# A change to a kernel

A Trainium2 kernel in raw Bass. Each change is traced through the code before it is run; then its result is given, and at the end why.

## The inputs

From the reference program:

~~~python
kernel_name = 'mk_flamingo_gated_d1_seqx_r8_a8e2fe'
~~~

The reference program's inputs, by name, type and shape:

~~~text
x: float32 [4, 256, 256]
ctx_2048: float32 [4, 256, 256]
g_xattn: float32 [1]
g_ffn: float32 [1]
L0_xattn_ln_w: float32 [256]
L0_xattn_ln_b: float32 [256]
L0_xattn_wq: float32 [2048, 256]
L0_xattn_wq_scale: float32 []
L0_xattn_q_in_scale: float32 [256]
L0_xattn_wqx: float32 [2048, 256]
L0_xattn_wqx_scale: float32 []
L0_xattn_qx_in_scale: float32 [256]
L0_xattn_wk: float32 [1024, 256]
L0_xattn_wk_scale: float32 []
L0_xattn_k_in_scale: float32 [256]
L0_xattn_wv: float32 [1024, 256]
L0_xattn_wv_scale: float32 []
L0_xattn_v_in_scale: float32 [256]
L0_xattn_w_kv_x: float32 [2048, 256]
L0_xattn_qln_w: float32 [128]
L0_xattn_qln_b: float32 [128]
L0_xattn_kln_w: float32 [128]
L0_xattn_kln_b: float32 [128]
L0_xattn_qxln_w: float32 [128]
L0_xattn_qxln_b: float32 [128]
L0_xattn_kxln_w: float32 [128]
L0_xattn_kxln_b: float32 [128]
L0_xattn_wproj: float32 [256, 4096]
L0_xattn_proj_w_scale: float32 []
L0_xattn_proj_in_scale: float32 []
L0_xattn_proj_smooth: float32 [4096]
L0_ffn_gate_w: float32 [64, 256]
L0_ffn_gate_up_proj: float32 [64, 256, 192]
L0_ffn_down_proj: float32 [64, 96, 256]
L0_ffn_shared_gate_w: float32 [192, 256]
L0_ffn_shared_up_w: float32 [192, 256]
L0_ffn_shared_down_w: float32 [256, 192]
~~~

## The kernel

This version passes the check below. Parts that the changes do not touch are left out, as marked.

~~~python
import concourse.bass as bass
from concourse import mybir
from contextlib import ExitStack
def flamingo_kernel(nc: bass.Bass, t: dict, out: bass.AP):
    F32 = mybir.dt.float32
    F32R = mybir.dt.float32r
    BF16 = mybir.dt.bfloat16
    U16 = mybir.dt.uint16
    ALU = mybir.AluOpType
    ACT = mybir.ActivationFunctionType
    AX = mybir.AxisListType
    P = 128
    NB, SEQ, H = t["x"].shape
    D = t["L0_xattn_qln_w"].shape[0]
    G = t["L0_xattn_wk"].shape[0] // D
    HPG = t["L0_xattn_wq"].shape[0] // D // G
    T = NB * SEQ
    NT = T // P
    TPB = SEQ // P
# ... lines 20 to 22 left out
    E, _, I2 = t["L0_ffn_gate_up_proj"].shape
    I = I2 // 2
    SI = t["L0_ffn_shared_gate_w"].shape[0]
    K = 6
    CAP = 64
    NPAIR = E // 2
# ... lines 29 to 38 left out
    with ctx:
        def sb(name, shape, dt=F32, of=attn_mem):
            return of.enter_context(nc.sbuf_tensor(name, shape, dt))
        def sem(name):
            return ctx.enter_context(nc.semaphore(name))
        ident = sb("ident", [P, P], of=ctx)
        minus_half = sb("minus_half", [P, 16], of=ctx)
        scal = sb("scal", [P, 8], of=ctx)
# ... lines 47 to 50 left out
        gate = sb("gate", [P, 4], of=ctx)
# ... lines 52 to 105 left out
        aux_ps = attn_mem.enter_context(nc.psum_tensor("aux_ps", [P, 2, 512], F32))
        attn_mem.close()
        def sm(name, shape, dt=F32):
            return sb(name, shape, dt, of=ctx)
# ... lines 110 to 119 left out
        sguT = sm("sguT", [P, HC, 2 * SI])
        sdT = sm("sdT", [SI // 2, 2, H])
        sg_act = sm("sg_act", [P, 2, SI])
        s_up = sm("s_up", [P, 2, SI])
        s_act = sm("s_act", [P, 2, SI])
        s_actT = sm("s_actT", [SI // 2, 2, 2, P])
        lsh = sm("lsh", [P, NT, E])
# ... lines 127 to 136 stand in the diff
        tok_slot = sm("tok_slot", [P, NPAIR])
        idx_all = sm("idx_all", [P, NPAIR], mybir.dt.uint32)
        idx_cur = sm("idx_cur", [P, RING], mybir.dt.uint32)
        zero_row = sm("zero_row", [1, XW])
        gx = sm("gx", [P, RING, XW])
        gxT = sm("gxT", [P, 2, HC, P])
        w_slot = sm("w_slot", [P, 2])
# ... lines 144 to 150 left out
        work_ps = ctx.enter_context(nc.psum_tensor("work_ps", [P, 4, 512], F32))
        vec_loaded = sem("vec_loaded")
        scal_loaded = sem("scal_loaded")
        x_loaded = [sem(f"x_loaded{b}") for b in range(NB)]
# ... lines 155 to 179 left out
        aux_free = [sem("aux_free0"), sem("aux_free1")]
# ... lines 181 to 188 left out
        qk_hi_ready = {x: sem(f"qk_hi_ready_{x}") for x in ("TQ", "TX", "TKs", "TKx")}
        qk_lo_ready = {x: sem(f"qk_lo_ready_{x}") for x in ("TQ", "TX", "TKs", "TKx")}
# ... lines 191 to 200 left out
        gate_ready = sem("gate_ready")
# ... lines 202 to 206 left out
        f_const_ready = sem("f_const_ready")
        f_var_ready = sem("f_var_ready")
        f_rstd_ready = sem("f_rstd_ready")
# ... lines 210 to 212 left out
        fillers_ready = sem("fillers_ready")
        fT_filled = sem("fT_filled")
        fT_ready = sem("fT_ready")
        logits_done = sem("logits_done")
        lsh_ready = sem("lsh_ready")
        lexp_ready = sem("lexp_ready")
# ... lines 219 to 225 stand in the diff
        rows_stored = sem("rows_stored")
        shared_up_done = sem("shared_up_done")
        shared_silu_ready = sem("shared_silu_ready")
        shared_act_ready = sem("shared_act_ready")
        shared_T_filled = sem("shared_T_filled")
        shared_T_ready = sem("shared_T_ready")
# ... lines 232 to 247 left out
        NSUB = G * NB
        NU = NSUB // 2
        MAXLAG = 2
# ... lines 251 to 257 left out
        def sub(a):
            return Sub(a) if 0 <= a < NSUB else None
        def kv_at(i):
            n, t = (i + 1) // 2, 1 - i % 2
            return (n, t) if n < NU else None
        def kv_seq(n, t):
            return 0 if (n, t) == (0, 0) else 4 * n + 2 * t - 1
        def q_seq(a):
            return min(2 * a + 2, 2 * NSUB - 1)
# ... lines 267 to 276 left out
        def all_fills():
            names = [("KV", c, x, 0) for c, x in KV_ORDER] + [("WQ", 0, 0), ("WQ", 1, 0)]
            for i in range(NSUB + MAXLAG):
                s0, s1, s2 = sub(i), sub(i - 1), sub(i - 2)
# ... lines 281 to 293 left out
        class Fill:
            def __init__(self, *name):
                i = FILL_AT[name]
                self.bank, self.filled, self.free, self.drained = i % 2, i + 1, i // 2, i // 2 + 1
        def wait(eng, s, value):
            if not (isinstance(value, int) and value <= 0):
                eng.wait_ge(s, value)
# ... lines 301 to 316 left out
        def _(sp):
# ... lines 318 to 364 left out
            for j in range(G // 2):
# ... lines 366 to 373 left out
                sp.wait_ge(aux_filled, Fill("WQ", 1, 2 * j + 1).filled)
# ... lines 375 to 383 left out
                sp.wait_ge(aux_filled, Fill("WP", 1, 2 * j).filled)
                load_wp(2 * j + 1)
                sp.wait_ge(aux_filled, Fill("WP", 1, 2 * j + 1).filled)
                if j + 1 < G // 2:
                    load_wp(2 * j + 2)
            sp.wait_ge(qk_normed, 2 * NSUB)
            for u in range(2, RING):
                load_pair(u, u)
            sp.wait_ge(f_const_ready, 1)
            sp.dma_start(rows_dram[T:T + 1, :], zero_row[:, :]).then_inc(rows_stored, 16)
            sp.wait_ge(fillers_ready, 1)
            sp.wait_ge(scores_ready, 2)
            sp.dma_start(rows_dram[0:T, :].rearrange("(n p) w -> p n w", p=P), xs[:, :, :]).then_inc(rows_stored, 16)
# ... lines 397 to 404 left out
            sp.wait_ge(out_stored, 16 * (NT // 2))
        @block.gpsimd
        def _(pool):
            nc.gpsimd.memset(vec_rows[:, :], 0.0).then_inc(rows_clear, 1)
            nc.gpsimd.memset(ident[:, :], 0.0).then_inc(memset_done, 1)
# ... lines 410 to 412 left out
            for m, fill in ((ident, 1.0), (center, 1.0 - 1.0 / D)):
                nc.gpsimd.affine_select(out=m[:, :], in_=m[:, :], compare_op=ALU.not_equal, fill=fill,
                                        base=0, pattern=[[-1, P]], channel_multiplier=1).then_inc(const_ready, 1)
# ... lines 416 to 421 left out
            def quant_sub(b):
                pool.wait_ge(z_ready, b + 1)
                nc.gpsimd.tensor_tensor(xq[:, b, :, :, :].rearrange("p a c k -> p (a c) k"), q_y[b % 2], q_mg[b % 2],
                                        ALU.subtract).then_inc(xq_ready, 1)
# ... lines 426 to 429 left out
            def rstd_of(seq, last, w):
                at = slice(0, 4) if w == 4 else slice(4, 12)
                pool.wait_ge(ss_ready, seq + 1)
                pool.sem_inc(pool_turn, 1)
# ... lines 434 to 436 left out
                wait(pool, qk_normed, last + 1)
# ... lines 438 to 443 left out
            def p_norm(s, r):
                pool.wait_ge(rsum_ready, s.m + (r + 1))
                pool.sem_inc(pool_turn, 1)
# ... lines 447 to 450 left out
            def round_cat(s, ty):
                pool.wait_ge(magic_ready, s.a * 2 + (ty + 1))
                nc.gpsimd.tensor_tensor(yc_bf[:, ty, :], yc_bf[:, ty, :], mg_bf[:, ty, :], ALU.add
                                        ).then_inc(catq_ready, 1)
                pool.wait_ge(catq_ready, s.a * 4 + (2 * ty + 1))
                nc.gpsimd.tensor_tensor(catq[:, s.gi, ty * HPG:(ty + 1) * HPG, :].rearrange("p a b -> p (a b)"),
                                        yc_bf[:, ty, :], mg_bf[:, ty, :], ALU.subtract).then_inc(catq_ready, 1)
            def f_pow(b):
                pool.wait_ge(f_var_ready, b + 1)
                nt = slice(TPB * b, TPB * (b + 1))
                nc.gpsimd.tensor_tensor(f_rstd[:, nt], f_mv[:, nt, 1], minus_half[:, 0:TPB], ALU.pow
                                        ).then_inc(f_rstd_ready, 1)
            rstd_kv(0, 0)
# ... lines 464 to 473 stand in the diff
                    quant_sub(2)
                if s1:
                    p_norm(s1, 0)
                    p_norm(s1, 1)
                if s2:
                    round_cat(s2, 1)
                if s0:
# ... lines 481 to 486 left out
                if i == NSUB - 3:
                    f_pow(0)
                if i == NSUB - 1:
                    f_pow(1)
                if i == NSUB:
                    pool.wait_ge(qk_normed, 2 * NSUB)
                    nc.gpsimd.memset(xs[:, :, H + E:], -1.0).then_inc(fillers_ready, 1)
# ... lines 494 to 500 stand in the diff
            nc.gpsimd.affine_select(out=pick[:, :, :], in_=pick[:, :, :], compare_op=ALU.not_equal, fill=1.0,
                                    base=0, pattern=[[-1, 2], [-2, NPAIR]], channel_multiplier=1
                                    ).then_inc(f_const_ready, 1)
            nc.gpsimd.iota(iota_t[:, :], pattern=[[1, T]], base=0, channel_multiplier=0,
                           allow_small_or_imprecise_dtypes=True).then_inc(f_const_ready, 1)
            def shared_mult(n):
                pool.wait_ge(shared_silu_ready, n + 1)
                wait(pool, shared_T_filled, n - 1)
                nc.gpsimd.tensor_tensor(s_act[:, n % 2, :], s_up[:, n % 2, :], sg_act[:, n % 2, :],
                                        ALU.mult).then_inc(shared_act_ready, 1)
# ... lines 511 to 514 left out
            def gathers(it, first):
                if not first:
                    for u in range(RING):
                        pool.wait_ge(gx_loaded[u], it * 16)
                        pool.sem_inc(pool_turn, 1)
                nc.gpsimd.tensor_copy(idx_cur[:, :], idx_all[:, bass.ds(it * RING, RING)]).then_inc(idx_copied, 1)
                pool.wait_ge(idx_copied, it + 1)
                pool.sem_inc(pool_turn, 1)
                for u in range(RING):
                    if not first:
                        pool.wait_ge(gxT_filled, it * RING + (u - RING + 1))
                        pool.sem_inc(pool_turn, 1)
                        pool.wait_ge(w_slot_ready, it * RING + (u - RING + 1))
                        pool.sem_inc(pool_turn, 1)
# ... lines 529 to 535 left out
        def _(act):
# ... lines 537 to 548 left out
            def quant_y(b):
                act.wait_ge(yT_ready, b + 1)
                wait(act, xq_ready, b - 1)
# ... lines 552 to 556 left out
            def kv_hi(c, x, j):
                f = Fill("KV", c, x, j)
                dst = wkvT[:, 0, c, x, :]
                if j > 0:
                    act.wait_ge(proj_done, kv_seq(NB * j - 1, 1) + 1)
                act.wait_ge(aux_filled, f.filled)
                src = aux_ps[:, f.bank, :]
# ... lines 564 to 567 left out
                else:
                    nc.scalar.activation(dst, src, ACT.Copy).then_inc(whi_ready, 1)
            def wq_hi(c, g):
                f = Fill("WQ", c, g)
                dst = wqT[:, g % 2, 0, c, :]
                if g > 1:
                    act.wait_ge(proj_done, q_seq(2 * NB * (g // 2) - 2 + g % 2) + 1)
                act.wait_ge(aux_filled, f.filled)
                src = aux_ps[:, f.bank, :]
# ... lines 577 to 591 left out
            nc.scalar.activation(gate[:, 0:1], scal[:, 6:7], ACT.Tanh).then_inc(gate_ready, 1)
# ... lines 593 to 621 left out
            def evac_Tq(s, ty):
                f = Fill("TX" if ty else "TQ", s.a)
                if s.a == 0 and ty == 0:
                    act.wait_ge(xq_ready, NB - 1)
                act.wait_ge(aux_filled, f.filled)
                wait(act, qk_lo_ready["TX" if ty == 0 else "TQ"], s.a + ty)
                w = QW + 2 * ty
                nc.scalar.activation(qk_f[:, 0, :], aux_ps[:, f.bank, :],
                                     ACT.Identity, scale=vec[:, w:w + 1], bias=vec[:, w + 1:w + 2]
                                     ).then_inc(aux_free[f.bank], 1)
            def evac_Tk(n, ty):
                f = Fill("TKx" if ty else "TKs", n)
                if n == 0 and ty == 0:
                    act.wait_ge(xq_ready, NB - 1)
                act.wait_ge(aux_filled, f.filled)
                wait(act, qk_lo_ready["TKx" if ty == 0 else "TKs"], n + ty)
                w = KW + 2 * ty
                nc.scalar.activation(qk_f[:, 1, :], aux_ps[:, f.bank, :],
                                     ACT.Identity, scale=vec[:, w:w + 1], bias=vec[:, w + 1:w + 2]
                                     ).then_inc(aux_free[f.bank], 1)
            def q_hi(s, ty):
                x = "TX" if ty else "TQ"
                f = Fill(x, s.a)
                act.wait_ge(aux_free[f.bank], f.drained)
                wait(act, s_ready, s.m - (0 if ty else 2))
                full, (hi, lo) = qk_parts(x)
                nc.scalar.activation(hi, full, ACT.Copy).then_inc(qk_hi_ready[x], 1)
            def k_hi(n, ty):
                x = "TKx" if ty else "TKs"
                f = Fill(x, n)
                act.wait_ge(aux_free[f.bank], f.drained)
                wait(act, s_ready, 8 * n - (0 if ty else 2))
                full, (hi, lo) = qk_parts(x)
                nc.scalar.activation(hi, full, ACT.Copy).then_inc(qk_hi_ready[x], 1)
            def exps(s, r):
                act.wait_ge(max_ready, s.m + (r + 1))
                wait(act, pT_filled, s.m + (r - 3))
# ... lines 659 to 663 left out
            def y_of(s, ty):
                f = Fill("Vx" if ty else "Vs", s.a)
                if s.a == 0 and ty == 0:
                    act.wait_ge(xq_ready, NB)
                act.wait_ge(aux_filled, f.filled)
                wait(act, magic_ready, s.a * 2 + (ty - 1))
# ... lines 670 to 674 left out
                ins.then_inc(aux_free[f.bank], 1)
            def shared_T(n):
                act.wait_ge(shared_T_filled, n + 1)
                nc.scalar.activation(s_actT[:, n % 2, :, :].rearrange("p a s -> p (a s)"),
                                     work_ps[0:SI // 2, 3, 0:2 * P], ACT.Copy).then_inc(shared_T_ready, 1)
            def evac_fT(i):
                act.wait_ge(fT_filled, i + 1)
                if i == 0:
                    nc.scalar.activation(gateT[:, :, :].rearrange("p c e -> p (c e)"), proj_ps[:, 0, 0:HC * E],
                                         ACT.Copy).then_inc(fT_ready, 1)
                else:
                    nc.scalar.activation(hxT[:, :, (i - 1) * SEQ:i * SEQ],
                                         proj_ps[:, F_BANK[i], :].rearrange("p (c k) -> p c k", c=HC), ACT.Copy
                                         ).then_inc(fT_ready, 1)
# ... lines 689 to 695 left out
            for i in range(NSUB + MAXLAG):
                s0, s1, s2, kv = sub(i), sub(i - 1), sub(i - 2), kv_at(i)
# ... lines 698 to 704 left out
                weights_hi(i, 1)
                if kv:
                    evac_v(*kv)
                if i == 0:
                    quant_y(3)
                if s1:
# ... lines 711 to 716 stand in the diff
                if s0:
                    squares_q(s0)
                weights_hi(i, 3)
                if s0 and s0.gi == 0:
                    evac_Tk(s0.n, 0)
                    k_hi(s0.n, 0)
                if s1:
                    exps(s1, 2)
                    exps(s1, 3)
                    y_of(s1, 0)
                if s0:
                    evac_Tq(s0, 0)
                    q_hi(s0, 0)
# ... lines 730 to 736 stand in the diff
                    (sguT[:, 0, :], work_ps[:, 1, 0:2 * SI]), (sguT[:, 1, :], work_ps[:, 2, 0:2 * SI]),
# ... lines 738 to 749 stand in the diff
                nc.scalar.activation(s_up[:, n % 2, :], work_ps[:, 1 + n % 2, SI:2 * SI], ACT.Copy)
                nc.scalar.activation(sg_act[:, n % 2, :], work_ps[:, 1 + n % 2, 0:SI], ACT.Silu
                                     ).then_inc(shared_silu_ready, 1)
                if n >= 1:
                    shared_T(n - 1)
            shared_T(NT - 1)
            def eo_hi(i, u):
                act.wait_ge(down_done, i + 1)
                wait(act, combined, i)
                nc.scalar.activation(eo[:, 0, :], work_ps[:, 3, 0:H], ACT.Copy, scale=w_slot[:, u % 2:u % 2 + 1]
                                     ).then_inc(eo_hi_ready, 1)
            def evac_gxT(i, u):
                act.wait_ge(gxT_filled, i + 1)
                wait(act, up_done, i - 1)
                nc.scalar.activation(gxT[:, u % 2, :, :].rearrange("p c s -> p (c s)"), work_ps[:, 0, 0:HC * P],
                                     ACT.Copy).then_inc(gxT_ready, 1)
            def silus(i):
                act.wait_ge(up_done, i + 1)
                nc.scalar.activation(silu_g[:, :], work_ps[:, 1, 0:I], ACT.Silu).then_inc(silu_ready, 1)
# ... lines 769 to 782 left out
        def _(dve):
            chain = [0]
            def link(ins):
                chain[0] += 1
                ins.then_inc(dve_chain, 1)
                dve.wait_ge(dve_chain, chain[0])
            def ln_step(scale, i, b):
                src = (x_sb, h_sb)[i]
# ... lines 791 to 822 left out
            def quant(b):
                y, mg = q_y[b % 2], q_mg[b % 2]
                dve.wait_ge(y_ready, b + 1)
                wait(dve, xq_ready, b - 1)
                link(nc.vector.tensor_scalar(y, y, FP8_MAX, -FP8_MAX, ALU.min, ALU.max))
                link(nc.vector.tensor_scalar(mg.bitcast(U16), y.bitcast(U16), 0x7F80, None, ALU.bitwise_and))
                link(nc.vector.tensor_scalar(mg, mg, 2.0 ** -6, 24.0, ALU.max, ALU.mult))
                nc.vector.tensor_tensor(y, y, mg, ALU.add).then_inc(z_ready, 1)
            def ctx_lo(i):
                dve.wait_ge(ctxhi_ready, i + 1)
                c, part = i // 2, slice((i % 2) * 512, (i % 2 + 1) * 512)
                nc.vector.tensor_tensor(ctxT[:, 1, c, part], pT_ps[:, i % 2, :, :].rearrange("p a b -> p (a b)"),
                                        ctxT[:, 0, c, part].bitcast(F32), ALU.subtract).then_inc(ctx_ready, 1)
            W_COUNT = {name: i + 1 for i, name in enumerate(n for n in all_fills() if n[0] in ("KV", "WQ"))}
            WP_COUNT = {name: i + 1 for i, name in enumerate(n for n in all_fills() if n[0] == "WP")}
            def kv_lo(c, x, j):
                f = Fill("KV", c, x, j)
                hi = wkvT[:, 0, c, x, :].bitcast(F32)
                lo = wkvT[:, 1, c, x, :]
                src = aux_ps[:, f.bank, :]
# ... lines 843 to 850 left out
            def wq_lo(c, g):
                f = Fill("WQ", c, g)
                hi = wqT[:, g % 2, 0, c, :].bitcast(F32)
                lo = wqT[:, g % 2, 1, c, :]
                src = aux_ps[:, f.bank, :]
                dve.wait_ge(whi_ready, W_COUNT["WQ", c, g])
                for a, ty in ((0, 0), (256, 3)):
                    ins = nc.vector.scalar_tensor_tensor(lo[:, a:a + 256], src[:, a:a + 256], wscale[:, ty, c:c + 1],
                                                         hi[:, a:a + 256], ALU.mult, ALU.subtract)
                ins.then_inc(aux_free[f.bank], 1)
# ... lines 861 to 876 left out
            def wp_lo(ty, g):
# ... lines 878 to 880 left out
                nc.vector.tensor_tensor(wpT[:, g % 2, 1, blk, :].rearrange("p a b -> p (a b)"),
                                        aux_ps[:, f.bank, :],
                                        wpT[:, g % 2, 0, blk, :].rearrange("p a b -> p (a b)").bitcast(F32),
                                        ALU.subtract).then_inc(aux_free[f.bank], 1)
            def weights_lo(i, slot):
                for kind, a, *at in weight_fills(i, slot):
                    {"KV": kv_lo, "WQ": wq_lo, "WP": wp_lo}[kind](a, *at)
            def sums(seq, w):
                dve.wait_ge(sq_ready, seq + 1)
                nc.vector.tensor_reduce(ss[:, w - 4:2 * w - 4], sq[:, 0:w * D].rearrange("p (a d) -> p a d", d=D), AX.X,
                                        ALU.add).then_inc(ss_ready, 1)
            def scaled_kv(n, t):
                dve.wait_ge(rstd_ready, kv_seq(n, t) + 1)
                dve.wait_ge(v_ready, 2 * n + t + 1)
                if n > 0:
                    dve.wait_ge(aux_filled, Fill("TKx", n - 1).filled)
                nc.vector.tensor_tensor(
                    k_tok[:, t, :].rearrange("p (x a d) -> p x a d", x=2, d=D),
                    proj_ps[:, :, 0:2 * D].rearrange("p x (a d) -> p x a d", d=D),
                    rstd[:, 0:4].rearrange("p (x a) -> p x a", x=2).unsqueeze(3).to_broadcast([P, 2, 2, D]),
                    ALU.mult).then_inc(qk_normed, 1)
            def scaled_q(s):
                dve.wait_ge(rstd_ready, q_seq(s.a) + 1)
                if s.a > 0:
                    dve.wait_ge(aux_filled, Fill("TX", s.a - 1).filled)
                nc.vector.tensor_tensor(
                    q_tok[:, :, :].rearrange("p x (a d) -> p x a d", d=D),
                    proj_ps[:, :, :].rearrange("p x (a d) -> p x a d", d=D),
                    rstd[:, 4:12].rearrange("p (x a) -> p x a", x=2).unsqueeze(3).to_broadcast([P, 2, 4, D]),
                    ALU.mult).then_inc(qk_normed, 1)
            def qk_lo(n, x):
                dve.wait_ge(qk_hi_ready[x], n + 1)
                full, (hi, lo) = qk_parts(x)
                nc.vector.tensor_tensor(lo, full, hi.bitcast(F32), ALU.subtract).then_inc(qk_lo_ready[x], 1)
            def maxes(s, r):
                dve.wait_ge(s_ready, s.m + (r + 1))
                nc.vector.tensor_reduce(negmax[:, r, :], s_ps[:, r % 2, :, :], AX.X, ALU.max, negate=True
                                        ).then_inc(max_ready, 1)
            def recip(s, r):
                dve.wait_ge(exp_done, s.m + (r + 1))
                nc.vector.reciprocal(rsum[:, r, :], psum_row[:, r, :]).then_inc(rsum_ready, 1)
            def evac_pT(s, r):
                dve.wait_ge(pT_filled, s.m + (r + 1))
                if s.a > 0:
                    dve.wait_ge(aux_filled, Fill("Vs" if r < 2 else "Vx", s.a - 1).filled)
                nc.vector.tensor_copy(pT_sb[:, r // 2, r % 2, :, :], pT_ps[:, r % 2, :, :]).then_inc(pT_ready, 1)
            def magic(s, ty):
                f = Fill("Vx" if ty else "Vs", s.a)
                dve.wait_ge(aux_free[f.bank], f.drained)
                wait(dve, catq_ready, s.a * 4 + 2 * (ty - 1))
                nc.vector.tensor_scalar(yc_bf[:, ty, :], y_bf[:, ty, :], FP8_MAX, -FP8_MAX, ALU.min, ALU.max
                                        ).then_inc(round_chain, 1)
                dve.wait_ge(round_chain, s.a * 4 + (2 * ty + 1))
                nc.vector.tensor_scalar(mg_bf[:, ty, :].bitcast(U16), yc_bf[:, ty, :].bitcast(U16), 0x7F80, None,
                                        ALU.bitwise_and).then_inc(round_chain, 1)
                dve.wait_ge(round_chain, s.a * 4 + (2 * ty + 2))
                nc.vector.tensor_scalar(mg_bf[:, ty, :], mg_bf[:, ty, :], 2.0 ** -6, 24.0, ALU.max, ALU.mult
                                        ).then_inc(magic_ready, 1)
            def add_acc(s):
                f = Fill("O", s.a)
                dve.wait_ge(aux_filled, f.filled)
                dst = acc[:, TPB * s.b:TPB * (s.b + 1), :].rearrange("p a b -> p (a b)")
                if s.g == 0:
                    ins = nc.vector.tensor_copy(dst, aux_ps[:, f.bank, :])
                else:
                    ins = nc.vector.tensor_tensor(dst, aux_ps[:, f.bank, :], dst, ALU.add)
                ins.then_inc(aux_free[f.bank], 1)
            def wait_sum(b):
                f = Fill("O", NSUB - 2 * NB + 2 * b + 1)
                dve.wait_ge(aux_free[f.bank], f.drained)
            def x1_stats(b):
                tiles = range(TPB * b, TPB * (b + 1))
                for n in tiles:
                    nc.vector.scalar_tensor_tensor(x_sb[:, n, :], acc[:, n, :], gate[:, 1:2], x_sb[:, n, :],
                                                   ALU.mult, ALU.add).then_inc(x1_ready, 1)
                dve.wait_ge(x1_ready, TPB * (b + 1))
                for n in tiles:
                    ins = nc.vector.bn_stats(f_stat[:, n, :], x_sb[:, n, :])
                link(ins)
                for n in tiles:
                    ins = nc.vector.bn_aggr(f_mv[:, n, :], f_stat[:, n, :])
                link(ins)
                nt = slice(TPB * b, TPB * (b + 1))
                nc.vector.tensor_scalar_add(f_mv[:, nt, 1], f_mv[:, nt, 1], EPS).then_inc(f_var_ready, 1)
            def x1_norm(b):
                dve.wait_ge(f_rstd_ready, b + 1)
                for n in range(TPB * b, TPB * (b + 1)):
# ... lines 968 to 1048 stand in the diff
                                        ).then_inc(lsh_ready, 1)
            def choose(i, lo, hi):
                dve.wait_ge(lexp_ready, i + 1)
                link(nc.vector.tensor_reduce(lsum[:, lo:hi], lexp[:, lo:hi, :], AX.X, ALU.add))
                link(nc.vector.reciprocal(lrec[:, lo:hi], lsum[:, lo:hi]))
                nc.vector.tensor_tensor(scores_v[:, lo:hi, :], lexp[:, lo:hi, :],
                                        lrec[:, lo:hi].unsqueeze(2).to_broadcast([P, hi - lo, E]), ALU.mult
                                        ).then_inc(scores_ready, 1)
                dve.wait_ge(scores_ready, i + 1)
                for n in range(lo, hi):
                    ins = nc.vector.max(top8[:, n, :], scores_v[:, n, :])
                link(ins)
                link(nc.vector.memset(top8[:, lo:hi, K:8], -1.0))
                dve.wait_ge(fillers_ready, 1)
# ... lines 1063 to 1088 stand in the diff
            nc.vector.tensor_copy(tok_slot[:, :], work_ps[:, 0, 0:NPAIR]).then_inc(idx_ready, 1)
            dve.wait_ge(idx_ready, 2)
            dve.wait_ge(f_const_ready, 4)
            def take_scores(it, i, u):
                dve.wait_ge(gx_loaded[u], it * 16 + 16)
                for e in range(2):
                    half = slice(e * CAP, (e + 1) * CAP)
                    ins = nc.vector.tensor_scalar(w_slot[half, u % 2:u % 2 + 1],
                                                  gx[half, u, :][:, bass.ds(i * 2 + (H + e), 1)],
                                                  1.0, None, ALU.mult)
                ins.then_inc(w_slot_ready, 1)
            def eo_lo(i, u):
                dve.wait_ge(eo_hi_ready, i + 1)
                nc.vector.scalar_tensor_tensor(eo[:, 1, :], work_ps[:, 3, 0:H], w_slot[:, u % 2:u % 2 + 1],
                                               eo[:, 0, :].bitcast(F32), ALU.mult, ALU.subtract).then_inc(eo_ready, 1)
            def build_onehot(i, u):
                wait(dve, combined, i - 1)
                nc.vector.tensor_scalar(onehot[:, u % 2, :], iota_t[:, :], tok_slot[:, bass.ds(i, 1)], None,
                                        ALU.is_equal).then_inc(onehot_ready, 1)
            def gated(i):
                dve.wait_ge(silu_ready, i + 1)
                wait(dve, hidT_filled, i)
                nc.vector.tensor_tensor(hid[:, :], work_ps[:, 1, I:2 * I], silu_g[:, :], ALU.mult
                                        ).then_inc(hid_ready, 1)
            def evac_hidT(i):
                dve.wait_ge(hidT_filled, i + 1)
                wait(dve, down_done, i)
                nc.vector.tensor_copy(hidT[:, :], work_ps[0:I, 2, 0:P]).then_inc(hidT_ready, 1)
# ... lines 1117 to 1129 left out
            dve.wait_ge(gate_ready, 2)
            dve.wait_ge(combined, NPAIR)
            for n in range(NT):
                nc.vector.scalar_tensor_tensor(x_sb[:, n, :], out_ps[:, n, :], gate[:, 2:3], x_sb[:, n, :],
                                               ALU.mult, ALU.add).then_inc(x2_ready, 1)
        @block.tensor
        def _(pe):
            pe.wait_ge(const_ready, 2)
            def transpose_h(b):
                pe.wait_ge(h_ready, [st[1:] for st in LN_STEPS if st[0]].index((1, b)) + 1)
                wait(pe, yT_ready, b - 1)
# ... lines 1141 to 1145 left out
            def transpose_ctx(i):
                pe.wait_ge(ctx_loaded, 16)
                wait(pe, ctx_ready, i - 1)
# ... lines 1149 to 1160 left out
            def fill_kv(c, x, j):
                f = Fill("KV", c, x, j)
                pe.wait_ge(w_loaded[x], 64 * j + 32 if x == 1 or j == 0 else 64 * j)
                wait(pe, aux_free[f.bank], f.free)
                center_or_turn(aux_ps[:, f.bank, :], w_raw[:, 4 * x:4 * x + 4, :], c, 2)
            def fill_wq(c, g):
# ... lines 1167 to 1171 left out
                wait(pe, aux_free[f.bank], f.free)
# ... lines 1173 to 1175 left out
            nc.tensor.transpose(proj_ps[:, 0, 0:P], vec_rows[:, :], ident[:, :]).then_inc(vec_filled, 1)
# ... lines 1177 to 1249 left out
            def scores(s, k):
                ty, h = k // 2, k % 2
                pe.wait_ge(qk_lo_ready["TKx" if ty else "TKs"], s.n + 1)
                pe.wait_ge(qk_lo_ready["TX" if ty else "TQ"], s.a + 1)
                if s.a == 0 and k < 2:
                    pe.wait_ge(yT_ready, 3 + k)
                wait(pe, exp_done, s.m + (k - 1))
# ... lines 1257 to 1261 left out
            def fill_pT(s, r):
                pe.wait_ge(p_ready, s.m + (r + 1))
                wait(pe, pT_ready, s.m + (r - 1))
# ... lines 1265 to 1304 left out
            def fill_fT(i):
                if i == 0:
                    pe.wait_ge(raw_loaded, 16 * 4)
                    pe.wait_ge(qk_normed, 2 * NSUB)
                    pe.wait_ge(v_ready, 2 * NU)
                    for c in range(HC):
                        ins = nc.tensor.transpose(proj_ps[:, 0, c * E:(c + 1) * E], gate_raw[:, c * P:(c + 1) * P],
                                                  ident[0:E, 0:E])
                else:
                    pe.wait_ge(hx_ready, i)
                    if i >= 2:
                        pe.wait_ge(fT_ready, {2: 1, 3: 3, 4: 4}[i])
                    for c in range(HC):
                        for tt in range(TPB):
                            ins = nc.tensor.transpose(proj_ps[:, F_BANK[i], c * SEQ + tt * P:c * SEQ + (tt + 1) * P],
                                                      xs[:, TPB * (i - 1) + tt, c * P:(c + 1) * P], ident[:, :])
                ins.then_inc(fT_filled, 1)
            def router_logits(b):
                pe.wait_ge(fT_ready, b + 2)
                for n in range(TPB * b, TPB * (b + 1)):
                    for c in range(HC):
                        ins = nc.tensor.matmul(proj_ps[:, 1, n * E:(n + 1) * E], hxT[:, c, n * P:(n + 1) * P],
                                               gateT[:, c, :], start=(c == 0), stop=(c == HC - 1))
                ins.then_inc(logits_done, 1)
# ... lines 1329 to 1333 left out
            for i in range(NSUB + MAXLAG):
                s0, s1, s2, kv = sub(i), sub(i - 1), sub(i - 2), kv_at(i)
                if kv:
                    project_kv(*kv)
                if s2:
                    fill_pT(s2, 3)
                if s1:
                    fill_Tq(s1, 1)
                fill_weights(i, 1)
# ... lines 1343 to 1350 stand in the diff
                if s0:
                    project_q(s0)
                if s1:
                    fill_pT(s1, 0)
                    fill_pT(s1, 1)
                fill_weights(i, 3)
                if s0 and s0.gi == 0:
# ... lines 1358 to 1364 left out
                if s0:
                    fill_Tq(s0, 0)
                if s1:
                    fill_pT(s1, 2)
                if s0 and s0.gi == 0:
                    fill_Tk(s0.n, 1)
# ... lines 1371 to 1382 stand in the diff
                for a in range(4):
                    ins = nc.tensor.transpose(work_ps[:, 1 + c, a * (SI // 2):(a + 1) * (SI // 2)],
                                              shared_raw[:, a, c * P:(c + 1) * P], ident[0:SI // 2, 0:SI // 2])
                ins.then_inc(prep_filled, 1)
            for a in range(2):
                for o in range(HC):
                    ins = nc.tensor.transpose(work_ps[0:SI // 2, 3, a * H + o * P:a * H + (o + 1) * P],
# ... lines 1390 to 1393 left out
            def shared_up(n):
                pe.wait_ge(prep_ready, 2 + n % 2)
                wait(pe, shared_silu_ready, n - 1)
# ... lines 1397 to 1400 left out
            def shared_transpose(n):
                pe.wait_ge(shared_act_ready, n + 1)
                wait(pe, shared_T_ready, n)
                for a in range(2):
                    ins = nc.tensor.transpose(work_ps[0:SI // 2, 3, a * P:(a + 1) * P],
                                              s_act[:, n % 2, a * (SI // 2):(a + 1) * (SI // 2)], ident[:, :])
                ins.then_inc(shared_T_filled, 1)
            def shared_down(n):
                pe.wait_ge(shared_T_ready, n + 1)
                for a in range(2):
                    nc.tensor.matmul(out_ps[:, n, :], s_actT[:, n % 2, a, :], sdT[:, a, :],
# ... lines 1412 to 1424 stand in the diff
                shared_down(n)
            pe.wait_ge(tok_ready, 1)
            pe.wait_ge(f_const_ready, 3)
            for e in range(2):
                ins = nc.tensor.matmul(work_ps[e * CAP:(e + 1) * CAP, 0, 0:NPAIR], tok[:, :], pick[:, e, :],
                                       start=True, stop=True)
            ins.then_inc(slots_done, 1)
            def transpose_gx(it, i, u):
                pe.wait_ge(gx_loaded[u], it * 16 + 16)
                wait(pe, gxT_ready, i)
                for c in range(HC):
                    ins = nc.tensor.transpose(work_ps[:, 0, c * P:(c + 1) * P], gx[:, u, c * P:(c + 1) * P],
                                              ident[:, :])
                ins.then_inc(gxT_filled, 1)
            def up(it, i, u):
                pe.wait_ge(gxT_ready, i + 1)
                pe.wait_ge(wx_loaded[u], it * 32 + 32)
                wait(pe, hid_ready, i)
# ... lines 1443 to 1454 left out
            def transpose_hid(i):
                pe.wait_ge(hid_ready, i + 1)
                wait(pe, hidT_ready, i)
                nc.tensor.transpose(work_ps[0:I, 2, 0:P], hid[:, :], ident[:, :]).then_inc(hidT_filled, 1)
            def down(i, u):
                pe.wait_ge(hidT_ready, i + 1)
                wait(pe, eo_ready, i)
# ... lines 1462 to 1506 left out
~~~

## The check

Each version is built for the chip and then run in the instruction-level simulator with its race detector on. The run must end, and the outputs must be finite and agree with the reference within bounds. A version can fail by a data race, a semaphore race, a deadlock, NaN or inf, wrong values, a read of memory that it has not written, or a refusal by the build. The simulator fills memory that was never written with NaN and refuses most reads of bytes that still belong to an earlier tile. The race detector takes semaphore waits and drains, with what follows from them, as order. Queue order serves between TensorE's matmuls and transposes, except in the row-tile case below; on another engine it does not order a compute instruction's write after an earlier compute instruction's read, whatever the distance. It also counts as data races, when nothing orders them, two engines on one PSUM bank and 32-partition quadrant, reads included; two matmuls from different row tiles of one tiling mode into one bank and quadrant; and two Pool instructions in which different Q7 cores both read or both write the same 16 partitions, the cores being counted from each operand's start partition. A wait on an engine's compute instruction covers its earlier compute instructions. Most reads of SBUF or PSUM bytes last written under another tensor's name are refused, padding included.

## Change 1, to the kernel above

~~~diff
--- before.py
+++ after.py
@@ -127,10 +127,11 @@
         lexp = sm("lexp", [P, NT, E])
         top8 = sm("top8", [P, NT, 8])
         marked = sm("marked", [P, NT, E + 2])
-        mask = sm("mask", [P, NT, E])
+        mask = sm("mask", [P, NT // 2, 2, E])
         iota_t = sm("iota_t", [P, T])
-        from_end = sm("from_end", [E, T])
-        rank = sm("rank", [E, T])
+        from_end = sm("from_end", [P, T // 2])
+        rank = sm("rank", [P, T // 2])
+        cand = sm("cand", [P, 2 * CAP])
         firsts = sm("firsts", [E, CAP])
         tok = sm("tok", [E, CAP])
         pick = sm("pick", [E, 2, NPAIR])
@@ -219,7 +220,8 @@
         scores_ready = sem("scores_ready")
         mask_ready = sem("mask_ready")
         maskT_filled = sem("maskT_filled")
-        rank_ready = sem("rank_ready")
+        halves_ready = sem("halves_ready")
+        upper_moved = sem("upper_moved")
         tok_ready = sem("tok_ready")
         slots_done = sem("slots_done")
         idx_ready = sem("idx_ready")
@@ -464,10 +466,10 @@
             quant_sub(1)
             for i in range(NSUB + MAXLAG):
                 s0, s1, s2, kv = sub(i), sub(i - 1), sub(i - 2), kv_at(i)
+                if s2:
+                    round_cat(s2, 0)
                 if i == NSUB + 1:
                     f_pow(2)
-                if s2:
-                    round_cat(s2, 0)
                 if kv:
                     rstd_kv(*kv)
                 if i == 0:
@@ -494,7 +496,7 @@
             f_pow(NB - 1)
             pool.wait_ge(x1_ready, NT)
             nc.gpsimd.memset(zero_row[:, :], 0.0).then_inc(f_const_ready, 1)
-            nc.gpsimd.iota(from_end[:, :], pattern=[[-1, T]], base=T, channel_multiplier=0,
+            nc.gpsimd.iota(from_end[:, :], pattern=[[-1, T // 2]], base=T, channel_multiplier=0,
                            allow_small_or_imprecise_dtypes=True).then_inc(f_const_ready, 1)
             nc.gpsimd.memset(pick[:, :, :], 0.0).then_inc(f_const_clear, 1)
             pool.wait_ge(f_const_clear, 1)
@@ -711,6 +713,8 @@
                     q_hi(s1, 1)
                     exps(s1, 0)
                     exps(s1, 1)
+                if i == NSUB + 1:
+                    evac_fT(2)
                 if s2:
                     y_of(s2, 1)
                 weights_hi(i, 2)
@@ -730,7 +734,8 @@
                 if i == NSUB:
                     evac_fT(0)
                     evac_fT(1)
-                    evac_fT(2)
+            act.wait_ge(lsh_ready, 1)
+            nc.scalar.activation(lexp[:, 0:NT // 2, :], lsh[:, 0:NT // 2, :], ACT.Exp).then_inc(lexp_ready, 1)
             evac_fT(3)
             act.wait_ge(x1_ready, NT)
             for i, (dst, src) in enumerate((
@@ -738,12 +743,9 @@
                     (sdT[:, :, :].rearrange("p a h -> p (a h)"), work_ps[0:SI // 2, 3, :]))):
                 act.wait_ge(prep_filled, i + 1)
                 nc.scalar.activation(dst, src, ACT.Copy).then_inc(prep_ready, 1)
-                if i == 1:
-                    act.wait_ge(lsh_ready, 1)
-                    nc.scalar.activation(lexp[:, 0:NT - TPB, :], lsh[:, 0:NT - TPB, :], ACT.Exp).then_inc(lexp_ready, 1)
             evac_fT(4)
             act.wait_ge(lsh_ready, 2)
-            nc.scalar.activation(lexp[:, NT - TPB:, :], lsh[:, NT - TPB:, :], ACT.Exp).then_inc(lexp_ready, 1)
+            nc.scalar.activation(lexp[:, NT // 2:, :], lsh[:, NT // 2:, :], ACT.Exp).then_inc(lexp_ready, 1)
             for n in range(NT):
                 act.wait_ge(shared_up_done, n + 1)
                 wait(act, shared_act_ready, n - 1)
@@ -968,81 +970,11 @@
                     ins = nc.vector.tensor_scalar(xs[:, n, 0:H], x_sb[:, n, :], f_mv[:, n, 0:1], f_rstd[:, n:n + 1],
                                                   ALU.subtract, ALU.mult)
                 ins.then_inc(hx_ready, 1)
-            sums(0, 4)
-            quant(1)
-            scaled_kv(0, 0)
-            wq_lo(0, 0)
-            wq_lo(1, 0)
-            for i in range(NSUB + MAXLAG):
-                s0, s1, s2, kv = sub(i), sub(i - 1), sub(i - 2), kv_at(i)
-                if i == NSUB + 1:
-                    x1_norm(2)
-                if kv:
-                    sums(kv_seq(*kv), 4)
-                if i == 0:
-                    quant(2)
-                if s1:
-                    maxes(s1, 0)
-                weights_lo(i, 1)
-                if s1:
-                    maxes(s1, 1)
-                    qk_lo(s1.a, "TX")
-                    recip(s1, 0)
-                if kv:
-                    scaled_kv(*kv)
-                if s1:
-                    recip(s1, 1)
-                if s2:
-                    magic(s2, 1)
-                if i == NSUB:
-                    x1_norm(0)
-                    x1_norm(1)
-                weights_lo(i, 2)
-                if s1:
-                    maxes(s1, 2)
-                    evac_pT(s1, 0)
-                if s0:
-                    sums(q_seq(s0.a), 8)
-                if i == 0:
-                    quant(3)
-                if s1:
-                    evac_pT(s1, 1)
-                weights_lo(i, 3)
-                if i >= 3:
-                    add_acc(sub(i - 3))
-                if s1:
-                    maxes(s1, 3)
-                    recip(s1, 2)
-                if s0:
-                    scaled_q(s0)
-                if s1:
-                    recip(s1, 3)
-                if s0 and s0.gi == 0:
-                    qk_lo(s0.n, "TKs")
-                if s1:
-                    evac_pT(s1, 2)
-                    magic(s1, 0)
-                if s0:
-                    qk_lo(s0.a, "TQ")
-                if s0 and s0.gi == 0:
-                    qk_lo(s0.n, "TKx")
-                if s1:
-                    evac_pT(s1, 3)
-                if i == NSUB - 4:
-                    dve.wait_ge(gate_ready, 1)
-                    link(nc.vector.tensor_scalar(gate[:, 1:2], gate[:, 0:1], scal[:, 4:5], scal[:, 5:6],
-                                                 ALU.mult, ALU.mult))
-                if i in (NSUB - 4, NSUB - 2, NSUB):
-                    wait_sum((i - NSUB + 4) // 2)
-                    x1_stats((i - NSUB + 4) // 2)
-            f = Fill("O", NSUB - 2)
-            dve.wait_ge(aux_free[f.bank], f.drained)
-            add_acc(sub(NSUB - 1))
             logits = proj_ps[:, 1, :].rearrange("p (n e) -> p n e", e=E)
             scores_v = xs[:, :, H:H + E]
-            early, late = (0, NT - TPB), (NT - TPB, NT)
+            early, late = (0, NT // 2), (NT // 2, NT)
             def logits_less_max(i, lo, hi):
-                dve.wait_ge(logits_done, NB - 1 + i)
+                dve.wait_ge(logits_done, NB // 2 * (i + 1))
                 link(nc.vector.tensor_reduce(nlmax[:, lo:hi], logits[:, lo:hi, :], AX.X, ALU.max, negate=True))
                 nc.vector.tensor_tensor(lsh[:, lo:hi, :], logits[:, lo:hi, :],
                                         nlmax[:, lo:hi].unsqueeze(2).to_broadcast([P, hi - lo, E]), ALU.add
@@ -1063,26 +995,99 @@
                 for n in range(lo, hi):
                     ins = nc.vector.match_replace(marked[:, n, :], top8[:, n, :], xs[:, n, H:], -2.0)
                 link(ins)
-                nc.vector.tensor_scalar(mask[:, lo:hi, :], marked[:, lo:hi, 0:E], -2.0, None, ALU.is_equal
+                nc.vector.tensor_scalar(mask[:, :, i, :], marked[:, lo:hi, 0:E], -2.0, None, ALU.is_equal
                                         ).then_inc(mask_ready, 1)
+            sums(0, 4)
+            quant(1)
+            scaled_kv(0, 0)
+            wq_lo(0, 0)
+            wq_lo(1, 0)
+            for i in range(NSUB + MAXLAG):
+                s0, s1, s2, kv = sub(i), sub(i - 1), sub(i - 2), kv_at(i)
+                if kv:
+                    sums(kv_seq(*kv), 4)
+                if i == 0:
+                    quant(2)
+                if s1:
+                    maxes(s1, 0)
+                weights_lo(i, 1)
+                if s1:
+                    maxes(s1, 1)
+                    qk_lo(s1.a, "TX")
+                    recip(s1, 0)
+                if kv:
+                    scaled_kv(*kv)
+                if s1:
+                    recip(s1, 1)
+                if s2:
+                    magic(s2, 1)
+                if i == NSUB + 1:
+                    logits_less_max(0, *early)
+                weights_lo(i, 2)
+                if s1:
+                    maxes(s1, 2)
+                    evac_pT(s1, 0)
+                if s0:
+                    sums(q_seq(s0.a), 8)
+                if i == 0:
+                    quant(3)
+                if s1:
+                    evac_pT(s1, 1)
+                weights_lo(i, 3)
+                if i >= 3:
+                    add_acc(sub(i - 3))
+                if s1:
+                    maxes(s1, 3)
+                    recip(s1, 2)
+                if s0:
+                    scaled_q(s0)
+                if s1:
+                    recip(s1, 3)
+                if i in (NSUB - 1, NSUB):
+                    x1_norm(i - NSUB + 1)
+                if s0 and s0.gi == 0:
+                    qk_lo(s0.n, "TKs")
+                if s1:
+                    evac_pT(s1, 2)
+                    magic(s1, 0)
+                if s0:
+                    qk_lo(s0.a, "TQ")
+                if s0 and s0.gi == 0:
+                    qk_lo(s0.n, "TKx")
+                if s1:
+                    evac_pT(s1, 3)
+                if i == NSUB - 4:
+                    dve.wait_ge(gate_ready, 1)
+                    link(nc.vector.tensor_scalar(gate[:, 1:2], gate[:, 0:1], scal[:, 4:5], scal[:, 5:6],
+                                                 ALU.mult, ALU.mult))
+                if i in (NSUB - 4, NSUB - 2, NSUB):
+                    wait_sum((i - NSUB + 4) // 2)
+                    x1_stats((i - NSUB + 4) // 2)
+            x1_norm(2)
+            choose(0, *early)
+            f = Fill("O", NSUB - 2)
+            dve.wait_ge(aux_free[f.bank], f.drained)
+            add_acc(sub(NSUB - 1))
             wait_sum(NB - 1)
             x1_stats(NB - 1)
-            logits_less_max(0, *early)
             x1_norm(NB - 1)
-            choose(0, *early)
             logits_less_max(1, *late)
             choose(1, *late)
             dve.wait_ge(f_const_ready, 2)
-            for i in range(2):
-                dve.wait_ge(maskT_filled, i + 1)
-                part = slice(i * 512, (i + 1) * 512)
-                nc.vector.tensor_tensor(rank[:, part], work_ps[0:E, 0, :], from_end[:, part], ALU.mult
-                                        ).then_inc(rank_ready, 1)
-            dve.wait_ge(rank_ready, 2)
-            for r in range(CAP // 8):
-                link(nc.vector.max(firsts[:, 8 * r:8 * r + 8], rank[:, :]))
-                if r < CAP // 8 - 1:
-                    link(nc.vector.match_replace(rank[:, :], firsts[:, 8 * r:8 * r + 8], rank[:, :], 0.0))
+            dve.wait_ge(maskT_filled, 1)
+            link(nc.vector.tensor_tensor(rank[:, :], work_ps[:, 0, :], from_end[:, :], ALU.mult))
+            def first_ones(dst, src):
+                for r in range(CAP // 8):
+                    ins = nc.vector.max(dst[:, 8 * r:8 * r + 8], src)
+                    link(ins)
+                    if r < CAP // 8 - 1:
+                        link(nc.vector.match_replace(src, dst[:, 8 * r:8 * r + 8], src, 0.0))
+            first_ones(cand[:, 0:CAP], rank[:, :])
+            dve.sem_inc(halves_ready, 1)
+            dve.wait_ge(upper_moved, 1)
+            link(nc.vector.tensor_scalar(cand[0:E, CAP:2 * CAP], work_ps[0:E, 0, 0:CAP], float(T // 2), 0.0,
+                                         ALU.subtract, ALU.max))
+            first_ones(firsts, cand[0:E, :])
             nc.vector.tensor_scalar(tok[:, :], firsts[:, :], -1.0, float(T), ALU.mult, ALU.add).then_inc(tok_ready, 1)
             dve.wait_ge(slots_done, 1)
             nc.vector.tensor_copy(idx_all[:, :], work_ps[:, 0, 0:NPAIR]).then_inc(idx_ready, 1)
@@ -1343,8 +1348,13 @@
                 if s1:
                     scores(s1, 0)
                     scores(s1, 1)
+                if i == NSUB + 1:
+                    fill_fT(2)
                 if s2:
                     fill_pv(s2, 1)
+                if i == NSUB + 1:
+                    router_logits(0)
+                    router_logits(1)
                 fill_weights(i, 2)
                 if s1:
                     scores(s1, 2)
@@ -1371,12 +1381,8 @@
                 if i == NSUB:
                     fill_fT(0)
                     fill_fT(1)
-                    fill_fT(2)
-                    router_logits(0)
-                    router_logits(1)
-                if i == NSUB + 1:
-                    fill_fT(3)
             fill_op(sub(NSUB - 1))
+            fill_fT(3)
             router_logits(2)
             pe.wait_ge(x1_ready, NT)
             for c in range(HC):
@@ -1412,13 +1418,16 @@
                                      start=(a == 0 and n % 2 == 0), stop=False, skip_group_check=True)
             shared_up(0)
             shared_up(1)
-            for i in range(2):
-                pe.wait_ge(mask_ready, i + 1)
-                wait(pe, rank_ready, i)
-                for j in range(4):
-                    ins = nc.tensor.transpose(work_ps[0:E, 0, j * P:(j + 1) * P], mask[:, 4 * i + j, :], ident[:, :])
-                ins.then_inc(maskT_filled, 1)
+            pe.wait_ge(mask_ready, 2)
+            for j in range(NT // 2):
+                ins = nc.tensor.transpose(work_ps[:, 0, j * P:(j + 1) * P],
+                                          mask[:, j, :, :].rearrange("p a e -> p (a e)"), ident[:, :])
+            ins.then_inc(maskT_filled, 1)
             for n in range(NT):
+                if n == 5:
+                    pe.wait_ge(halves_ready, 1)
+                    nc.tensor.matmul(work_ps[0:E, 0, 0:CAP], ident[:, E:2 * E], cand[:, 0:CAP], start=True, stop=True
+                                     ).then_inc(upper_moved, 1)
                 shared_transpose(n)
                 if n + 2 < NT:
                     shared_up(n + 2)
~~~

### Trace

1. The hunks in order.
- `mask` becomes `[P, NT // 2, 2, E]`. `from_end` and `rank` go from `[E, T]` to `[P, T // 2]`. `cand` `[P, 2 * CAP]` is new.
- Semaphore `rank_ready` goes; `halves_ready` and `upper_moved` arrive.
- Pool: `f_pow(2)` moves behind `round_cat(s2, 0)`, and the `from_end` iota is shortened.
- ACT: `evac_fT(2)` moves to trip NSUB+1 before `y_of(s2, 1)`; the first Exp moves before `evac_fT(3)`; the Exp ranges become 4 and 4 tiles.
- DVE: the router helpers are defined before the loop. `x1_norm(0)` and `(1)` run at NSUB-1 and NSUB after `scaled_q`, `logits_less_max(0)` at NSUB+1, and `x1_norm(2)` and `choose(0)` after the loop. Expert ranks are found in two halves.
- PE: `fill_fT(2)` and `router_logits(0)`, `(1)` run at NSUB+1, `fill_fT(3)` after the loop. There are four 128-wide mask transposes, and a move matmul at n == 5.

2. Shapes. The removed DVE loop makes two parts of 512 columns, so T = 1024 and NT = 8. With NT = 8 and TPB 2, NB = 4. The `[E, 2, NPAIR]` pick and `CAP = 64` over two half tiles of 128 slots fit P = 2 * CAP. The `(a e)` transpose into 128 partitions and `ident[:, E:2 * E]` need E = 64; the old `proj_ps[:, 1, n * E:...]` for 8 tiles in one 512-word bank agrees with that.

3. Mask layout. `choose(0)` writes `mask[:, :, 0, :]` from `marked[:, 0:4, 0:E]`, and `choose(1)` writes `mask[:, :, 1, :]` from tiles 4..7; both sides are [128, 4, 64]. The transpose for j = 0 puts tile 0 on partitions 0..63 and tile 4 on 64..127, columns 0..127; j = 3 puts tiles 3 and 7 in columns 384..511. Partition e therefore holds tokens 0..511, and 64+e holds 512..1023. All 512 columns of bank 0 are written before DVE reads them, and PE waits `mask_ready, 2` for both halves.

4. Values. `from_end` is 1024-c for c = 0..511. A lower token gives 1024..513, correct as T-token. An upper token 512+c gives 1024-c and should give 512-c. `float(T // 2), 0.0, ALU.subtract, ALU.max` yields 512-c for a chosen one, range 1..512, and turns an empty 0 into -512, then 0. The final `tok` is T minus that, so an empty slot is 1024, the zero row. Taking 64 from each half and then 64 of the 128 keeps the first 64. Repeated zeros in `match_replace` are replaced by zero, harmlessly. The numbers hold.

5. Is the move matmul legal and initialised? The stationary `ident[:, 64:128]` is [128, 64], the moving `cand[:, 0:64]` is [128, 64], the output is `work_ps[0:64, 0, 0:64]`, fp32. `first_ones(cand[:, 0:CAP], rank[:, :])` writes all 128 partitions in eight `max` calls, so no NaN enters the sum. Each output is one integer up to 1024 plus zeros. `start=True` overwrites the old mask data.

6. Order around it. Every DVE step in `first_ones` is linked, so `dve.sem_inc(halves_ready, 1)` follows a wait for the last `max`. Had the increment stood behind an unwaited op it would be no completion signal, as the PSUM page of the Trainium skill warns of a trailing nop. PE writes bank 0 only after that wait, and DVE's rank read was linked earlier. DVE reads bank 0 after `upper_moved, 1` and then overwrites `cand`, which the same wait also frees of PE's read. The next PE write to bank 0 waits `tok_ready`. The shared work uses banks 1, 2 and 3. DVE needs nothing from PE trips n ≥ 5, so no cycle forms.

7. Logits counts. `NB // 2 * (i + 1)` gives 2 and 4; the old form gave 3 and 4. Router 0 and 1 cover tiles 0..3, which are `early`. Router 2 then writes bank 1 of `proj_ps`, which DVE may still be reading. The PSUM page of the Trainium skill says such an overlap on one bank and quadrant is an error. Router 2 waits `fT_ready, 4`, whose fourth increment is `evac_fT(3)`. ACT issues that only after `act.wait_ge(lsh_ready, 1)`, and `lsh_ready` comes from the second logits read, the first being linked. The collision is closed by that wait.

8. F banks. `fill_fT(2)` waits `hx_ready` 2 and `fT_ready` 1, and router 0 waits 2, after bank 1's transposed tile is evacuated if `F_BANK[1]` is 1 (its line is left out). Router 1 waits 3, supplied by `evac_fT(2)`. `fill_fT(3)` still comes behind `fT_ready` 3. Filling order 0, 1, 2, 3 matches ACT's evacuation order.

9. Cycle at trip NSUB+1? PE: `fill_fT(2)` needs `x1_norm(1)`, issued by DVE at NSUB, whose `f_rstd_ready` 2 comes from `f_pow(1)` at Pool trip NSUB-1, fed by `x1_stats(1)` at NSUB-2. ACT evacuates it and then runs `y_of(s2, 1)`, fed by `fill_pv(s2, 1)`, which PE issues directly after. DVE's `magic(s2, 1)` follows, then `logits_less_max(0)` waits for routers 0 and 1, which need only ACT's `evac_fT(2)`. Pool: `round_cat(s2, 0)` needs magic from NSUB, and `f_pow(2)` needs `x1_stats(2)` from the end of NSUB. No loop is visible.

10. First trip of the moved norm: at NSUB-1, `f_rstd_ready` 1 comes from `f_pow(0)` at NSUB-3, with `x1_stats(0)` at NSUB-4. After the loop, `x1_norm(2)` needs `f_rstd_ready` 3; `choose(0)` needs `lexp_ready` 1, which ACT gives after its loop, and `fillers_ready` from Pool at NSUB. None waits on the later `add_acc(sub(NSUB - 1))`. `fill_fT(3)` after `fill_op` needs `hx_ready` 3, in order.

11. Does early writing hit attention bytes? `attn_mem.close()` precedes the `sm` tensors, so `xs`, `lsh`, `lexp`, `top8`, `marked` and `mask` may lie over attention buffers. At NSUB-1 `x1_norm(0)` follows the final `scaled_q`; its `rstd_ready` wait implies the projections and squares are done. Reads of `q_tok` by `fill_Tq` can still be pending, and at NSUB+1 so can reads of `yc_bf`, `catq`, `wpT` and `acc`. The declarations that fix those addresses are left out, so overlap can be neither shown nor excluded.

12. Shifted space: `from_end` shrinks from 4096 to 2048 B, `rank` likewise, and `cand` adds 512 B, so later tensors move down 3584 B. The total shrinks, so capacity is fine. The moved `sm` buffers could meet different attention bytes.

13. The printed lines give correct values, closed bank sharing and no cycle. The riskiest new access is DVE's read of logits bank 1 beside router 2, closed by `act.wait_ge(lsh_ready, 1)` ahead of `evac_fT(3)`. The residual danger is a data race through reused SBUF from the earlier writes. The forecast is a pass, with that reservation.

Verdict before the run: it passes the check (chance of passing: 66 in 100).

### Result

The version passed the check. It also gave the right result on a Trainium2 chip.

## Why change 1 passed

A near version failed with a data race:

~~~text
RaceCondition: Serialization hazard (Pool instruction with Q7 core 4 writing SBUF partitions 64-79 then Pool instruction with Q7 core 0 writing SBUF partitions 64-79): the earlier instruction is Pool instruction #540 and engine Pool is only synchronized with Pool instructions through #539 when the current instruction issues; two Q7 cores both reading, or both writing, the same 16 SBUF partitions at the same time can corrupt data and hang the Pool engine (seen on trn2 hardware). Make the Pool engine wait for the earlier instruction's completion before it issues the current one.
Earlier instruction:
[cut]
~~~

From that version to this one:

~~~diff
--- before.py
+++ after.py
@@ -497,7 +497,6 @@
             pool.wait_ge(x1_ready, NT)
             nc.gpsimd.memset(zero_row[:, :], 0.0).then_inc(f_const_ready, 1)
-            for half in range(2):
-                nc.gpsimd.iota(from_end[half * E:(half + 1) * E, :], pattern=[[-1, T // 2]], base=T - half * (T // 2),
-                               channel_multiplier=0, allow_small_or_imprecise_dtypes=True).then_inc(f_const_ready, 1)
+            nc.gpsimd.iota(from_end[:, :], pattern=[[-1, T // 2]], base=T, channel_multiplier=0,
+                           allow_small_or_imprecise_dtypes=True).then_inc(f_const_ready, 1)
             nc.gpsimd.memset(pick[:, :, :], 0.0).then_inc(f_const_clear, 1)
             pool.wait_ge(f_const_clear, 1)
@@ -1075,5 +1074,5 @@
             logits_less_max(1, *late)
             choose(1, *late)
-            dve.wait_ge(f_const_ready, 3)
+            dve.wait_ge(f_const_ready, 2)
             dve.wait_ge(maskT_filled, 1)
             link(nc.vector.tensor_tensor(rank[:, :], work_ps[:, 0, :], from_end[:, :], ALU.mult))
@@ -1087,5 +1086,6 @@
             dve.sem_inc(halves_ready, 1)
             dve.wait_ge(upper_moved, 1)
-            link(nc.vector.tensor_copy(cand[0:E, CAP:2 * CAP], work_ps[0:E, 0, 0:CAP]))
+            link(nc.vector.tensor_scalar(cand[0:E, CAP:2 * CAP], work_ps[0:E, 0, 0:CAP], float(T // 2), 0.0,
+                                         ALU.subtract, ALU.max))
             first_ones(firsts, cand[0:E, :])
             nc.vector.tensor_scalar(tok[:, :], firsts[:, :], -1.0, float(T), ALU.mult, ALU.add).then_inc(tok_ready, 1)
@@ -1094,5 +1094,5 @@
             nc.vector.tensor_copy(tok_slot[:, :], work_ps[:, 0, 0:NPAIR]).then_inc(idx_ready, 1)
             dve.wait_ge(idx_ready, 2)
-            dve.wait_ge(f_const_ready, 5)
+            dve.wait_ge(f_const_ready, 4)
             def take_scores(it, i, u):
                 dve.wait_ge(gx_loaded[u], it * 16 + 16)
@@ -1434,5 +1434,5 @@
                 shared_down(n)
             pe.wait_ge(tok_ready, 1)
-            pe.wait_ge(f_const_ready, 4)
+            pe.wait_ge(f_const_ready, 3)
             for e in range(2):
                 ins = nc.tensor.matmul(work_ps[e * CAP:(e + 1) * CAP, 0, 0:NPAIR], tok[:, :], pick[:, e, :],
~~~

The place most easily broken is the one `from_end` iota on Pool, because the table now spans 128 partitions, one group of E for each token half. The near version wrote it in two parts, the second at `from_end[half * E:(half + 1) * E, :]` with half = 1. E is 64, so that operand starts at partition 64 and core 0 writes partitions 64-79.

The message reports core 4 writing 64-79 in Pool #540, then core 0 on the same partitions, with Pool synchronized only through #539. The second iota is the only differing Pool line that starts at 64. The part of the message shown does not name the earlier line; `f_pow(NB - 1)` is likely, since it writes `f_rstd` on 128 partitions from start 0 and nothing printed makes Pool wait for it before the iota. The first half iota covers only 0-63, so it cannot be core 4's write.

The deciding rule is in the message and in the description of the check: two cores may not write the same 16 partitions unordered, cores being counted from the operand's start. Here `from_end[:, :]` with `base=T` starts at 0, so core 4 keeps 64-79 in both instructions. The same `f_pow` is still unwaited when this iota issues, and equal starts protect it.

One base gives the upper half 1024-c, so `float(T // 2), 0.0, ALU.subtract, ALU.max` restores 512-c and returns empty slots to 0.

The trace in hindsight. The forecast was right. Steps 3 to 7 decided it: mask layout, the 512 offset, the ordering of bank 0, and `act.wait_ge(lsh_ready, 1)` holding router 2 off the logits bank. One sentence of step 6 is too wide: DVE does need something from trip n == 5, the move matmul that signals `upper_moved`. What holds is that DVE reaches `halves_ready` without anything from trips n ≥ 5, so its conclusion that no cycle forms stands. No other step's conclusion fails. The gap is Pool: step 1 lists "the `from_end` iota is shortened", but no step compares Q7 core ranges or start partitions with the Pool writes before it, and step 13 names a different access as the riskiest. Steps 11 and 12 rested on left-out declarations; the pass settles that the checker saw no race through reused SBUF there. Step 8's remark on `F_BANK[1]` also rested on a left-out line. The single chip run gave right values; it does not prove every ordering.

To carry over. When a Pool-written table is made to cover more partitions, compare the start partition of each Pool operand with those of earlier unwaited Pool instructions. A piece starting at 64 puts core 0 where a full-width instruction puts core 4, while one instruction from partition 0 keeps the cores aligned.
